# A change to a kernel

A Trainium2 kernel in Tile. Each change is traced through the code before it is run; then its result is given, and at the end why.

## The inputs

From the reference program:

~~~python
kernel_name = 'mk_adaln_d1_jaxref_r4_f38356'
_drawn_inputs = setup_inputs
def setup_inputs(seed: int=0):
    np.random.seed(seed)
    _w = jnp.asarray
    def _L0_attn_setup():
        import jax, jax.numpy as jnp
        import numpy as np
        HEADS = 16
        DIM_HEAD = 64
        SCALE = DIM_HEAD ** (-0.5)
        key = jax.random.key(seed)
        k1, k2, k3 = jax.random.split(key, 3)
        B, N, D = (4, 1024, 256)
        inner = HEADS * DIM_HEAD
        x = jax.random.normal(k1, (B, N, D), dtype=jnp.float32)
        w_qkv = jax.random.normal(k2, (D, 3 * inner), dtype=jnp.float32) * D ** (-0.5)
        w_out = jax.random.normal(k3, (inner, D), dtype=jnp.float32) * inner ** (-0.5)
        b_out = jnp.zeros((D,), dtype=jnp.float32)
        return {'x': x, 'w_qkv': w_qkv, 'w_out': w_out, 'b_out': b_out}
    _L0_attn_in = _L0_attn_setup()
    def _L0_ffn_setup():
        import jax, jax.numpy as jnp
        import numpy as np
        B, S, F, E, K = (4, 256, 256, 8, 2)
        H = 4 * F
        key = jax.random.key(seed)
        ks = jax.random.split(key, 7)
        def xavier(k, shape):
            fan_in, fan_out = (shape[-2], shape[-1])
            scale = jnp.sqrt(6.0 / (fan_in + fan_out))
            return jax.random.uniform(k, shape, jnp.float32, -scale, scale)
        return {'x': jax.random.normal(ks[0], (B, S, F), jnp.float32), 'Wg': xavier(ks[1], (F, E)), 'bg': jnp.zeros((E,), jnp.float32), 'W1': xavier(ks[2], (E, F, H)), 'b1': jnp.zeros((E, H), jnp.float32), 'W2': xavier(ks[3], (E, H, F)), 'b2': jnp.zeros((E, F), jnp.float32)}
    _L0_ffn_in = _L0_ffn_setup()
    _L0_c = _w((lambda *s: np.random.randn(*s).astype(np.float32) * 0.05)(1, 256))
    _L0_wmod = _w((lambda *s: np.random.randn(*s).astype(np.float32) * 0.05)(256, 6 * 256) * 256 ** (-0.5))
    _d = {'L0_attn_x': _L0_attn_in['x'], 'L0_attn_w_qkv': _L0_attn_in['w_qkv'], 'L0_attn_w_out': _L0_attn_in['w_out'], 'L0_attn_b_out': _L0_attn_in['b_out'], 'L0_ffn_Wg': _L0_ffn_in['Wg'], 'L0_ffn_bg': _L0_ffn_in['bg'], 'L0_ffn_W1': _L0_ffn_in['W1'], 'L0_ffn_b1': _L0_ffn_in['b1'], 'L0_ffn_W2': _L0_ffn_in['W2'], 'L0_ffn_b2': _L0_ffn_in['b2'], 'L0_c': _L0_c, 'L0_wmod': _L0_wmod}
    _x0 = _d['L0_attn_x']
    _d['L0_attn_x'] = jax.random.normal(jax.random.fold_in(jax.random.key(seed), 1), (1, 4096, 256), dtype=_x0.dtype)
    del _x0
    return _d
def setup_inputs(seed=0):
    import zlib
    import numpy as np
    out = dict(_drawn_inputs(seed))
    spreads = {'L0_attn_b_out': (0.0, 0.32),
     'L0_ffn_bg': (0.0, 0.504),
     'L0_ffn_b1': (0.0, 0.512),
     'L0_ffn_b2': (0.0, 0.417)}
    factors = {}
    for name, (base, spread) in spreads.items():
        noise = np.random.default_rng([zlib.crc32(name.encode()), seed]).standard_normal(out[name].shape)
        drawn = base * np.exp(spread * noise) if base else spread * noise
        out[name] = jnp.asarray(drawn.astype(out[name].dtype))
    for name, factor in factors.items():
        out[name] = (out[name] * factor).astype(out[name].dtype)
    return out
~~~

## The kernel

This version passes the check below. Parts that the changes do not touch are left out, as marked.

~~~python
from contextlib import ExitStack
from types import SimpleNamespace
import concourse.bass as bass
import concourse.tile as tile
from concourse import mybir
from concourse.masks import make_identity
from concourse._compat import with_exitstack
from concourse.ap import dram_disjoint_views
from concourse.bass import IndirectOffsetOnAxis, ds
FP = mybir.dt.float32
I32 = mybir.dt.int32
ENG = mybir.EngineType
AF = mybir.ActivationFunctionType
ALU = mybir.AluOpType
AX = mybir.AxisListType
P = 128
EPS = 1e-5
HEADS = 16
DH = 64
TPC = 4
BLK = 256
BT = BLK // P
class InOrder:
    def __init__(self, tc, engine):
        self.tc, self.engine, self.last = tc, engine, None
    def __getattr__(self, name):
        def call(*args, **kwargs):
            ins = getattr(self.engine, name)(*args, **kwargs)
            if self.last is not None:
# ... lines 30 to 32 left out
                self.tc.add_manual_dep(ins.ins, self.last.ins.name, order, reason="issue order")
# ... lines 34 to 53 left out
):
    nc = tc.nc
    dve, act, pool = (InOrder(tc, eng) for eng in (nc.vector, nc.scalar, nc.gpsimd))
    on = SimpleNamespace(pe=nc.tensor, dve=dve, act=nc.scalar, pool=nc.gpsimd, sp=nc.sync)
    _, N, D = x.shape
    INNER = HEADS * DH
    E, _, H = w1.shape
    KB = D // P
    HB = H // P
    PAIRS = HEADS // 2
    CH = TPC * P
    NCH = N // CH
    NT = N // P
    PPB = 4
# ... lines 68 to 80 stand in the diff
    ov = out[0].rearrange("(c p t) d -> c p t d", p=P, t=TPC)
    const = ctx.enter_context(tc.tile_pool(name="const", bufs=1))
    small = ctx.enter_context(tc.tile_pool(name="small", bufs=4))
    ident = const.tile([P, P], FP, tag="ident", name="ident")
    make_identity(nc, ident)
# ... lines 86 to 90 left out
    xs = [const.tile([P, TPC, D], FP, tag=f"x{i}", name=f"x{i}") for i in range(NCH)]
    hT = [const.tile([P, KB, CH], FP, tag=f"hT{i}", name=f"hT{i}") for i in range(NCH)]
    mv = const.tile([P, NT, 2], FP, tag="mv", name="mv")
    rstd = const.tile([P, NT], FP, tag="rstd", name="rstd")
# ... lines 95 to 97 left out
    weff = const.tile([P, KB, D + E], FP, tag="weff", name="weff")
    gate_w = const.tile([P, KB, 32], FP, tag="gate_w", name="gate_w")
    gate_c = const.tile([P, 2, 1, E], FP, tag="gate_c", name="gate_c")
    raw = const.tile([P, NT, E], FP, tag="raw", name="raw")
# ... lines 102 to 108 stand in the diff
    nc.gpsimd.memset(before, 1.0)
    nc.gpsimd.affine_select(
        before, before, pattern=[[1, P]], compare_op=ALU.is_gt, fill=0.0, base=0, channel_multiplier=-1
    )
    token = const.tile([P, NCH, TPC], I32, tag="token", name="token")
    nc.gpsimd.iota(token, pattern=[[CH, NCH], [1, TPC]], base=0, channel_multiplier=TPC)
    PADS = 1
    pad = const.tile([P, 1, PADS, ROW], FP, tag="pad", name="pad")
# ... lines 117 to 119 left out
    for lo, hi, base, step in (
        (0, EARLY, 0, 1),
        (EARLY, EARLY + PAIRED, 0, BT),
        (EARLY + PAIRED, NB, BT * PAIRED, 1),
        (NB, NB + E, 0, 1),
    ):
# ... lines 126 to 128 left out
    unit_no, exp_no = nums[:, :NB], nums[:, NB:]
# ... lines 130 to 136 left out
    region = const.tile([P, 1, E], FP, tag="region", name="region")
    nc.vector.tensor_scalar(region[:, 0, :], exp_no, float(N), None, ALU.mult)
    def transpose_chunk(pool, tag: str, src, i: int, col_scale: int, col_shift: int, plain):
        for kb in range(KB):
# ... lines 141 to 157 left out
    with tc.tile_pool(name="attn", bufs=1) as attn, tc.tile_pool(
        name="ps_w", bufs=2, space=bass.MemoryType.PSUM
    ) as ps_w:
        KA = NT - NCH
# ... lines 162 to 188 left out
        spare = qs_t[2].rearrange("p q w -> p (q w)")
# ... lines 190 to 197 left out
        wv = ka[0:KB]
        wvT = [ka[2 + z].rearrange("p (q f) -> p q f", f=D) for z in range(2)]
# ... lines 200 to 206 left out
        for half in range(2):
            cols = slice(half * 512, (half + 1) * 512)
# ... lines 209 to 221 left out
        nc.gpsimd.dma_start(bg_bc, bg.rearrange("(o e) -> o e", o=1).partition_broadcast(P))
        pads_v = routed.rearrange("(z g p r) w -> z p g (r w)", p=P, r=PADS, g=8)
        for z in range(E * N // (8 * P * PADS)):
# ... lines 225 to 231 stand in the diff
                nc.tensor.matmul(
                    pw[:, half * 512 : (half + 1) * 512],
                    hT[i][:, kb, t * P : (t + 1) * P],
                    w[:, kb, half * 512 : (half + 1) * 512],
# ... lines 236 to 238 left out
        with tc.tile_pool(name="ps_t", bufs=4, space=bass.MemoryType.PSUM) as ps_t:
# ... lines 240 to 411 left out
        with tc.tile_pool(name="ps_c", bufs=1, space=bass.MemoryType.PSUM) as ps_c:
            groups = [list(range(q, min(q + PPB, PAIRS))) for q in range(0, PAIRS, PPB)]
            pctx = [
                ps_c.tile([P, PPB, HW], FP, tag=f"c{g}", name=f"pctx{g}")
# ... lines 416 to 420 left out
            zeros = pad[0:1, 0, 0:1, :P]
            for acc in pctx:
                nc.tensor.matmul(
                    acc, zeros[:, 0, :], zeros[:, :, :HW].to_broadcast([1, PPB, HW]),
                    start=True, stop=False,
# ... lines 426 to 431 stand in the diff
            def exponents(s: int):
                n = order[s]
                ek = k_tile(n)
                qs, qv = split(s)
                pq = ps_w.tile([P, INNER], FP, tag="w", name="pq")
                for half in range(2):
# ... lines 438 to 444 left out
                act.activation(qv, qv, AF.Exp, scale=SCALE)
                (dve if s % 4 == 3 else pool).tensor_tensor(ek, ek, nk_bc, ALU.add)
                act.activation(ek, ek, AF.Exp)
            def softmax(s: int):
                _, qv = split(s)
# ... lines 450 to 456 stand in the diff
                    for j, q in enumerate(pairs):
                        for h in range(2):
                            nc.tensor.matmul(
                                pctx[g][h * DH : (h + 1) * DH, j, :],
                                ek[:, q * P + h * DH : q * P + (h + 1) * DH],
# ... lines 462 to 465 left out
            def after_context(s: int):
# ... lines 467 to 470 left out
                elif n < KB:
                    nc.sync.dma_start(wv[n], qkv_v[:, n, 2 * INNER :])
                elif n == 6:
                    nc.gpsimd.memset(ctxn, 0.0)
            nc.sync.dma_start(wo, w_out.rearrange("(q p) f -> p q f", p=P))
            for s in range(NT + LAG):
                if s < NT:
# ... lines 478 to 504 stand in the diff
                nc.vector.reciprocal(zr[:, q0 : q0 + nq, :], pctx[g][:, :nq, DH:HW])
                for hh in range(2):
                    r = slice(hh * DH, (hh + 1) * DH)
                    nc.vector.tensor_tensor(
                        ctxn[r, q0 : q0 + nq, r],
                        pctx[g][r, :nq, :DH],
# ... lines 511 to 524 left out
            for kb in range(KB):
                pw = ps_w.tile([P, D], FP, tag="w", name="pw")
                for q in range(PAIRS):
                    nc.tensor.matmul(
                        pw,
                        wvT[q // 4][:, q % 4, kb * P : (kb + 1) * P],
                        m_sb[q // 4][:, q % 4, :],
                        start=(q == 0),
                        stop=(q == PAIRS - 1),
# ... lines 534 to 546 stand in the diff
                ins.ins, other.ins, reason="the early blocks hold rows of the first chunks only"
            )
        mine.append(ins)
    residual_psum = ExitStack()
    ps_r = residual_psum.enter_context(
        tc.tile_pool(name="ps_r", bufs=3, space=bass.MemoryType.PSUM)
    )
    ps_s = residual_psum.enter_context(
# ... lines 555 to 574 stand in the diff
            for kb in range(KB):
                on.pe.transpose(
                    turned[:, fb, kb * P : (kb + 1) * P], weff[:, kb, fb * P : (fb + 1) * P], ident
                )
        weff_t = table.tile([P, KB, D], FP, tag="weff_t", name="weff_t")
        on.act.activation(weff_t, turned, AF.Identity)
        def rest():
            pw = ps_s.tile([P, KB, E], FP, tag="s", name="pwg")
            for kb in range(KB):
                for fb in range(KB):
                    on.pe.matmul(
                        pw[:, kb, :], weff_t[:, fb, kb * P : (kb + 1) * P], gate_w[:, fb, :E],
                        start=(fb == 0), stop=(fb == KB - 1),
                    )
# ... lines 589 to 619 stand in the diff
        def variance(self):
            t = self.tiles
            on.dve.tensor_scalar(rstd[:, t], mv[:, t, 1], EPS, None, ALU.add)
# ... lines 623 to 642 stand in the diff
            self.n0, self.nt = chunks[0] * TPC, len(chunks) * TPC
            self.full = [P, self.nt, E]
        def per_token(self, name):
            return gate.tile([P, GT, 1], FP, tag=name, name=name)[:, : self.nt, :]
        def per_expert(self, name):
            return gate.tile([P, GT, E], FP, tag=name, name=name)[:, : self.nt, :]
        def first_greatest(self, hot, src, name):
            best = self.per_token(f"{name}_best")
            on.dve.tensor_reduce(best, src, AX.X, ALU.max)
            on.dve.tensor_tensor(hot, src, best.to_broadcast(self.full), ALU.is_equal)
# ... lines 653 to 672 stand in the diff
            self.prob = prob = self.per_expert("prob")
            on.dve.tensor_tensor(
                prob, raw[:, tiles, :], later[:, tiles, :] if added is None else added, ALU.add
            )
            on.dve.tensor_tensor(
                prob, prob, rstd[:, tiles].unsqueeze(2).to_broadcast(full), ALU.mult
            )
            on.dve.tensor_tensor(prob, prob, gate_c[:, 0].to_broadcast(full), ALU.add)
            top = self.per_token("top")
            on.dve.tensor_reduce(top, prob, AX.X, ALU.max)
            on.dve.tensor_tensor(prob, prob, top.to_broadcast(full), ALU.subtract)
        def power(self):
            on.act.activation(self.prob, self.prob, AF.Exp)
        def choose(self):
            full, prob = self.full, self.prob
            tot = self.per_token("tot")
# ... lines 689 to 699 stand in the diff
            self.first_greatest(self.hots[:, 1], rest, "hot2")
            self.both = self.per_expert("both")
            on.dve.tensor_tensor(self.both, self.hots[:, 0], self.hots[:, 1], ALU.add)
        def places(self):
            self.pp = psum_of("pp", GT, E)[:, : self.nt, :]
            on.pe.matmul(self.pp, before, self.both, start=True, stop=False)
            for t in range(self.nt - 1):
                on.pe.matmul(
                    self.pp[:, t + 1 :, :],
                    ones,
                    self.both[:, t : t + 1, :].to_broadcast([P, self.nt - 1 - t, E]),
                    start=False,
                    stop=False,
# ... lines 713 to 730 stand in the diff
            on.dve.tensor_tensor(seen[:, 0, :], seen[:, 0, :], self.here, ALU.add)
            of_hot = gate.tile([P, 2, GT, E], FP, tag="of_hot", name="of_hot")[:, :, :nt, :]
# ... lines 733 to 759 stand in the diff
        i = flat(f"{name}_i", dtype=I32)
        f = flat(f"{name}_f")
        on.dve.tensor_scalar(f, src, float(add), None, ALU.add)
        on.dve.tensor_copy(i, f)
        on.dve.tensor_scalar(i, i, shift, None, ALU.arith_shift_right)
        on.dve.tensor_copy(dst, i)
    def running(dst, src, name):
        wide = table.tile([P, E, E], FP, tag=f"{name}_w", name=f"{name}_w")
        on.dve.tensor_tensor(wide, src.unsqueeze(1).to_broadcast([P, E, E]), upto, ALU.mult)
        on.dve.tensor_reduce(dst, wide, AX.X, ALU.add)
    def counts(name):
        pn = psum_of(f"p{name}", 1, E)[:, 0, :]
        on.pe.matmul(pn, ones, seen[:, 0, :], start=True, stop=True)
# ... lines 773 to 779 stand in the diff
        def of(x):
            return x.unsqueeze(1).to_broadcast(wide)
        own = table.tile(wide, FP, tag=f"{name}_own", name=f"{name}_own")
        tmp = table.tile(wide, FP, tag=f"{name}_tmp", name=f"{name}_tmp")
        info = table.tile([P, 2, nb], FP, tag=f"{name}_info", name=f"{name}_info")
        on.dve.tensor_tensor(own, fb, of(lo), ALU.is_ge)
# ... lines 786 to 792 stand in the diff
        if kinds == 1:
            on.dve.tensor_copy(mine[:, b0 : b0 + nb, :], own)
        else:
            on.dve.tensor_tensor(
                mine[:, b0 : b0 + nb, :], own[:, :, :E], own[:, :, E:], ALU.add
            )
        of_expert = tmp[:, :, :E]
        on.dve.tensor_tensor(
            of_expert,
            mine[:, b0 : b0 + nb, :],
            exp_no.unsqueeze(1).to_broadcast([P, nb, E]),
            ALU.mult,
        )
        on.dve.tensor_reduce(info[:, 1, :], of_expert, AX.X, ALU.add)
        on.dve.tensor_copy(where[:, :, b0 : b0 + nb], info)
# ... lines 808 to 821 stand in the diff
        lo, hi, base = flat("lo2", 2 * E), flat("hi2", 2 * E), flat("base2", 2 * E)
        two, bottom = flat("two"), flat("bottom", 1)
        whole(units, cnt, 7, P - 1, "units")
        on.dve.tensor_tensor(units, units, taken[:, 0, :], ALU.subtract)
        whole(pairs, units, 1, 0, "pairs")
# ... lines 827 to 832 left out
        on.dve.tensor_scalar(hi[:, E:], hi[:, E:], bottom, None, ALU.add)
        on.dve.tensor_tensor(lo[:, E:], hi[:, E:], single, ALU.subtract)
        on.dve.scalar_tensor_tensor(
            base[:, :E], taken[:, 0, :], float(P), region[:, 0, :], ALU.mult, ALU.add
        )
# ... lines 838 to 887 stand in the diff
            where[0:1, 0, b : b + 1], engines=[ENG.SP], min_val=0, max_val=E * N - nt * P,
            skip_runtime_bounds_check_because=IN_RANGE,
        )
        e = nc.values_load(
# ... lines 892 to 898 stand in the diff
        xg = xpool.tile([P, BT, ROW], FP, tag="xg", name="xg")
        ins = on.sp.dma_start(
            xg[:, :nt, :], routed[ds(first, nt * P), :].rearrange("(j p) w -> p j w", p=P)
# ... lines 902 to 908 stand in the diff
        return xg, w1_sb, b1_sb, w2_sb, b2_sb
    def prepare(b: int, xg):
        nt = tiles_of(b)
        xT = bpool.tile([P, KB, BLK], FP, tag="xT", name="xT")
        for kb in range(KB):
# ... lines 914 to 918 left out
            on.act.activation(
                xT[:, kb, : nt * P], pt[:, : nt * P], AF.Identity,
                bias=mod_sb[:, 2, kb : kb + 1], scale=mod_sb[:, 3, kb : kb + 1],
            )
        return xT
    def weights_of(b: int, xg):
        nt = tiles_of(b)
        who = npool.tile([P, BT], I32, tag="who", name="who")
# ... lines 927 to 935 left out
    def hidden(b: int, xT, b1_sb, w1_sb):
        rows = tiles_of(b) * P
# ... lines 938 to 952 left out
    def project(b: int, gl, w2_sb, b2_sb, who, gs):
        ys = []
        for j in range(tiles_of(b)):
            py = ps_b.tile([P, D], FP, tag="b", name="py")
            for hb in range(HB):
                on.pe.matmul(
                    py,
                    gl[:, hb, j * P : (j + 1) * P],
                    w2_sb[:, hb, :],
                    start=(hb == 0),
                    stop=(hb == HB - 1),
                )
# ... lines 965 to 976 stand in the diff
        done = []
        for j in range(len(ys)):
            ins = on.pool.indirect_dma_start(
                acc[:, j, :], None, out[0], IndirectOffsetOnAxis(ap=who[:, j : j + 1], axis=0),
# ... lines 981 to 986 stand in the diff
                out[0], IndirectOffsetOnAxis(ap=who[:, j : j + 1], axis=0), acc[:, j, :], None,
                bounds_check=N - 1, oob_is_err=False,
            )
            for i, other in done:
                if i != j:
                    tc.declare_no_dep(
# ... lines 993 to 998 stand in the diff
    def psum_of(name: str, *shape):
        if ps_a is None:
# ... lines 1001 to 1078 stand in the diff
    assert sorted(order_of) == list(range(NB))
    pending = None
    loads[1] = load(1)
    xT = prepare(0, loads[0][0])
    for s, b in enumerate(order_of):
        if s == EARLY:
            on.pe, on.dve, on.act, on.sp = nc.tensor, nc.vector, nc.scalar, nc.sync
        xg, w1_sb, b1_sb, w2_sb, b2_sb = loads.pop(b)
        if s + 2 < NB:
            loads[order_of[s + 2]] = load(order_of[s + 2])
        gl = hidden(b, xT, b1_sb, w1_sb)
        if s + 1 < NB:
            xT = prepare(order_of[s + 1], loads[order_of[s + 1]][0])
# ... lines 1092 to 1109 stand in the diff
]
_OUTS = [((1, 4096, 256), "float32")]
def kernel(**inputs):
# ... lines 1113 to 1119 left out
    for name in _INS:
        a = _np.ascontiguousarray(inputs[name])
        arrays[f"in_{name}_dram"] = a
        args.append(nc.dram_tensor(f"in_{name}_dram", a.shape, _mybir.dt.from_np(a.dtype), kind="ExternalInput").ap())
    for i, (shape, dtype) in enumerate(_OUTS):
        dt = _mybir.dt.from_np(_np.dtype(dtype))
        args.append(nc.dram_tensor(f"out_{i}_dram", shape, dt, kind="ExternalOutput").ap())
# ... lines 1127 to 1131 left out
~~~

## The check

Each version is built for the chip and then run in the instruction-level simulator with its race detector on. The run must end, and the outputs must be finite and agree with the reference within bounds. A version can fail by a data race, a semaphore race, a deadlock, NaN or inf, wrong values, a read of memory that it has not written, or a refusal by the build. The simulator fills memory that was never written with NaN and refuses most reads of bytes that still belong to an earlier tile. Tile gives a tile its slot at its first write; tiles of one tag take their slots in the order in which the code first writes them, while other ready work may be reordered; a deadlock over slots is found when the kernel is built.

## Change 1, to the kernel above

~~~diff
--- before.py
+++ after.py
@@ -68,13 +68,13 @@
     HW = DH + 1
     CW = 2 * HW
     SCALE = DH ** (-0.5)
-    FIRST = 2
-    EARLY = 9
+    FIRST = 3
+    EARLY = 5
     PAIRED = 27
     NB = EARLY + PAIRED + E
-    assert 2 * FIRST * CH - E * (P - 1) > (EARLY - 1) * P
-    assert 2 * N // P + E - 1 <= EARLY + 2 * PAIRED + E
-    GT = 2 * TPC
+    assert 2 * FIRST * CH - E * (BLK - 1) > (EARLY - 1) * BLK
+    assert 2 * N // P + E - 1 <= BT * (EARLY + PAIRED) + E
+    GT = 3 * TPC
     ROW = D + E + 8
     NOWHERE = 1 << 20
     xv = x[0].rearrange("(c p t) d -> c p t d", p=P, t=TPC)
@@ -102,7 +102,6 @@
     gab_bc = const.tile([P, D], FP, tag="gab_bc", name="gab_bc")
     bg_bc = const.tile([P, 1, E], FP, tag="bg_bc", name="bg_bc")
     routed = tc.dram_tile([E * N, ROW], FP, name="routed")
-    early_y = tc.dram_tile([(EARLY + 1) * P, D], FP, name="early_y")
     b1_d = tc.dram_tile([E, P, HB], FP, name="b1_d")
     b2_d = tc.dram_tile([E, D], FP, name="b2_d")
     before = const.tile([P, P], FP, tag="before", name="before")
@@ -225,7 +224,6 @@
             nc.sync.dma_start(
                 pads_v[z], pad.rearrange("p o r w -> p o (r w)").to_broadcast([P, 8, PADS * ROW])
             )
-        nc.sync.dma_start(early_y[EARLY * P :, :], pad[:, 0, 0, :D])
         def project_half(pw, n: int, half: int, w):
             i, t = divmod(n, TPC)
             for kb in range(KB):
@@ -426,6 +424,16 @@
                 )
             order = list(range(KA, NT)) + list(range(KA))
             LAG = 3
+            def turn_wv(q: int):
+                pv = ps_c.tile([P, 2, D], FP, tag="b", name="pv")
+                for j in range(2):
+                    for kb in range(KB):
+                        nc.tensor.transpose(
+                            pv[:, j, kb * P : (kb + 1) * P],
+                            wv[kb][:, (q + j) * P : (q + j + 1) * P],
+                            ident,
+                        )
+                nc.scalar.activation(wvT[q // 4][:, q % 4 : q % 4 + 2, :], pv, AF.Identity)
             def split(s: int):
                 qs = qs_t[s % NQ]
                 return qs, qs.rearrange("p q (h w) -> p q h w", w=HW)[:, :, :, :DH]
@@ -450,7 +458,7 @@
                 qsum = small.tile([P, PAIRS, 2, 1], FP, tag="qsum", name="qsum")
                 dve.tensor_reduce(qsum, qv, AX.X, ALU.add)
                 dve.reciprocal(qsum, qsum)
-                pool.tensor_tensor(qv, qv, qsum.to_broadcast([P, PAIRS, 2, DH]), ALU.mult)
+                (pool if s < NT - 2 else dve).tensor_tensor(qv, qv, qsum.to_broadcast([P, PAIRS, 2, DH]), ALU.mult)
             def add_context(s: int):
                 ek, qs = k_tile(order[s]), qs_t[s % NQ]
                 for g, pairs in enumerate(groups):
@@ -478,27 +486,16 @@
                     exponents(s)
                 if 1 <= s <= NT:
                     softmax(s - 1)
+                if s in (NT - 2, NT - 1, NT + 1, NT + 2):
+                    turn_wv({NT - 2: 0, NT - 1: 2, NT + 1: 4, NT + 2: 6}[s])
                 if s >= LAG:
                     add_context(s - LAG)
                     after_context(s - LAG)
-                    n = order[s - LAG]
-                    if n < KA and s % 2:
-                        i = n // 2
-                        if i < NCH:
-                            pool.tensor_tensor(
-                                xs[i], xs[i], gab_bc.unsqueeze(1).to_broadcast([P, TPC, D]), ALU.add
-                            )
-                    if n in (8, 10, 12, 14):
-                        q = n - 8
-                        pv = ps_c.tile([P, 2, D], FP, tag="b", name="pv")
-                        for j in range(2):
-                            for kb in range(KB):
-                                nc.tensor.transpose(
-                                    pv[:, j, kb * P : (kb + 1) * P],
-                                    wv[kb][:, (q + j) * P : (q + j + 1) * P],
-                                    ident,
-                                )
-                        nc.scalar.activation(wvT[q // 4][:, q % 4 : q % 4 + 2, :], pv, AF.Identity)
+                    i, rest = divmod(order[s - LAG], 3)
+                    if i < NCH and rest == 0:
+                        pool.tensor_tensor(
+                            xs[i], xs[i], gab_bc.unsqueeze(1).to_broadcast([P, TPC, D]), ALU.add
+                        )
             zr = small.tile([P, PAIRS, 1], FP, tag="zr", name="zr")
             for g, pairs in enumerate(groups):
                 nq, q0 = len(pairs), pairs[0]
@@ -534,13 +531,16 @@
                     )
                 nc.vector.tensor_tensor(weff[:, kb, :D], pw, ga_bc, ALU.mult)
     gate = ctx.enter_context(tc.tile_pool(name="gate", bufs=2))
+    rowpool = ctx.enter_context(tc.tile_pool(name="row", bufs=4))
     table = ctx.enter_context(tc.tile_pool(name="table", bufs=1))
-    wpool = ctx.enter_context(tc.tile_pool(name="experts", bufs=3))
+    w1_pool = ctx.enter_context(tc.tile_pool(name="w1", bufs=3))
+    w2_pool = ctx.enter_context(tc.tile_pool(name="w2", bufs=4))
     xpool = ctx.enter_context(tc.tile_pool(name="inputs", bufs=4))
     npool = ctx.enter_context(tc.tile_pool(name="numbers", bufs=10))
     bpool = ctx.enter_context(tc.tile_pool(name="block", bufs=2))
     lists = dram_disjoint_views(routed, 2 * NT)
     early_loads, later_sends = [], []
+    early_adds, later_stores = [], []
     def apart(ins, mine, others):
         for other in others:
             tc.declare_no_dep(
@@ -555,20 +555,19 @@
         tc.tile_pool(name="ps_s", bufs=2, space=bass.MemoryType.PSUM)
     )
     later = table.tile([P, NT, E], FP, tag="later", name="later")
-    def residual(i: int, cols: int):
-        pair = []
-        for t in range(TPC):
-            if t % 2 == 0:
-                pair.append(ps_r.tile([P, 2, 512], FP, tag="r", name="po"))
+    def residual(i: int, half: int, cols: int):
+        po = ps_r.tile([P, 2, 512], FP, tag="r", name="po")
+        for z in range(2):
+            t = 2 * half + z
             for kb in range(KB):
                 on.pe.matmul(
-                    pair[-1][:, t % 2, :cols],
+                    po[:, z, :cols],
                     hT[i][:, kb, t * P : (t + 1) * P],
                     weff[:, kb, :cols],
                     start=(kb == 0),
                     stop=(kb == KB - 1),
                 )
-        return pair
+        return po
     def attention_logits():
         turned = ps_s.tile([P, KB, D], FP, tag="s", name="turned")
         for fb in range(KB):
@@ -589,31 +588,35 @@
             on.dve.tensor_copy(weff[:, :, D:], pw)
         return rest
     def first_logits():
-        pl = ps_s.tile([P, FIRST * TPC, E], FP, tag="s", name="pl")
-        for n in range(FIRST * TPC):
-            i, t = divmod(n, TPC)
+        pl = ps_s.tile([P, TPC, E], FP, tag="s", name="pl")
+        for t in range(TPC):
             for kb in range(KB):
                 on.pe.matmul(
-                    pl[:, n, :], hT[i][:, kb, t * P : (t + 1) * P], weff[:, kb, D:],
+                    pl[:, t, :], hT[0][:, kb, t * P : (t + 1) * P], weff[:, kb, D:],
                     start=(kb == 0), stop=(kb == KB - 1),
                 )
         return pl
     def parked(i: int):
         return hT[i].rearrange("p kb (z d) -> p (kb z) d", d=D)
+    def keep_logits(i: int, half: int, po):
+        n = i * TPC + 2 * half
+        on.act.activation(later[:, n : n + 2, :], po[:, :, D : D + E], AF.Identity)
     def park(i: int):
-        for h, po in enumerate(residual(i, D + E)):
-            n = i * TPC + 2 * h
-            on.act.activation(parked(i)[:, 2 * h : 2 * h + 2, :], po[:, :, :D], AF.Identity)
-            on.act.activation(later[:, n : n + 2, :], po[:, :, D : D + E], AF.Identity)
-    def add(i: int, pair=None):
-        if pair is None:
-            on.dve.tensor_tensor(xs[i], xs[i], parked(i), ALU.add)
-        else:
-            for h, po in enumerate(pair):
-                two = xs[i][:, 2 * h : 2 * h + 2, :]
-                on.dve.tensor_tensor(two, two, po[:, :, :D], ALU.add)
+        for half in range(2):
+            po = residual(i, half, D + E)
+            on.act.activation(
+                parked(i)[:, 2 * half : 2 * half + 2, :], po[:, :, :D], AF.Identity
+            )
+            keep_logits(i, half, po)
+    def add_half(i: int, half: int, po):
+        two = xs[i][:, 2 * half : 2 * half + 2, :]
+        on.dve.tensor_tensor(two, two, po[:, :, :D], ALU.add)
+    def chunk_stats(i: int):
         for t in range(TPC):
             stats(i, t)
+    def add(i: int):
+        on.dve.tensor_tensor(xs[i], xs[i], parked(i), ALU.add)
+        chunk_stats(i)
     class Norm:
         def __init__(self, *chunks):
             self.tiles = slice(chunks[0] * TPC, (chunks[-1] + 1) * TPC)
@@ -623,20 +626,39 @@
         def root(self):
             t = self.tiles
             on.act.activation(rstd[:, t], rstd[:, t], AF.Sqrt)
+        def iterate(self):
+            v, y = mv[:, self.tiles, 1], rstd[:, self.tiles]
+            bits = [
+                table.tile([P, NT], I32, tag=f"bits{z}", name=f"bits{z}")[:, self.tiles]
+                for z in range(2)
+            ]
+            var, z = (x.bitcast(FP) for x in bits)
+            on.dve.tensor_scalar(var, v, EPS, None, ALU.add)
+            on.dve.tensor_scalar(bits[1], bits[0], 1, None, ALU.arith_shift_right)
+            on.dve.tensor_scalar(
+                y.bitcast(I32), bits[1], -1.0, float(0x5F3759DF), ALU.mult, ALU.add
+            )
+            for _ in range(4):
+                on.dve.tensor_tensor(z, y, y, ALU.mult)
+                on.dve.scalar_tensor_tensor(z, z, -0.5, var, ALU.mult, ALU.mult)
+                on.dve.scalar_tensor_tensor(y, z, 1.5, y, ALU.add, ALU.mult)
+            self.shifts()
         def finish(self):
             t = self.tiles
             on.dve.reciprocal(rstd[:, t], rstd[:, t])
+            self.shifts()
+        def shifts(self):
+            t = self.tiles
             on.dve.scalar_tensor_tensor(
                 shift[:, t], mv[:, t, 0], -1.0, rstd[:, t], ALU.mult, ALU.mult
             )
     shift = table.tile([P, NT], FP, tag="shift", name="shift")
     def store(i: int):
-        on.sp.dma_start(ov[i], xs[i])
+        ins = on.sp.dma_start(ov[i], xs[i])
+        if i >= FIRST:
+            apart(ins, later_stores, early_adds)
     seen = table.tile([P, 1, E], FP, tag="seen", name="seen")
     nc.vector.memset(seen, 0.0)
-    NF = FIRST * TPC
-    early_hots = table.tile([P, 2, NF, E], FP, tag="early_hots", name="early_hots")
-    early_dest = table.tile([P, 2, NF, 1], FP, tag="early_dest", name="early_dest")
     class Route:
         def __init__(self, *chunks):
             self.chunks = chunks
@@ -653,20 +675,22 @@
             on.dve.tensor_tensor(hot, hot, rank.to_broadcast(self.full), ALU.mult)
             on.dve.tensor_reduce(best, hot, AX.X, ALU.max)
             on.dve.tensor_tensor(hot, hot, best.to_broadcast(self.full), ALU.is_equal)
-        def rows(self):
-            self.row = gate.tile([P, GT, ROW], FP, tag="row", name="row")[:, : self.nt, :]
-            for c, i in enumerate(self.chunks):
-                rows = self.row[:, c * TPC : (c + 1) * TPC, :]
+        def begin_rows(self):
+            self.row = []
+            for i in self.chunks:
+                row = rowpool.tile([P, TPC, ROW], FP, tag="row", name="row")
                 on.pool.tensor_copy(
-                    rows[:, :, D + E :].bitcast(I32),
+                    row[:, :, D + E :].bitcast(I32),
                     token[:, i, :].unsqueeze(2).to_broadcast([P, TPC, ROW - D - E]),
                 )
-                for t in range(TPC):
-                    n = i * TPC + t
-                    on.act.activation(
-                        rows[:, t, :D], xs[i][:, t, :], AF.Identity,
-                        bias=shift[:, n : n + 1], scale=rstd[:, n : n + 1],
-                    )
+                self.row.append(row)
+        def rows(self, c: int = 0):
+            for t in range(TPC):
+                n = self.n0 + c * TPC + t
+                on.act.activation(
+                    self.row[c][:, t, :D], xs[self.chunks[c]][:, t, :], AF.Identity,
+                    bias=shift[:, n : n + 1], scale=rstd[:, n : n + 1],
+                )
         def distances(self, added=None):
             full = self.full
             tiles = slice(self.n0, self.n0 + self.nt)
@@ -689,11 +713,7 @@
             on.dve.tensor_reduce(tot, prob, AX.X, ALU.add)
             on.dve.reciprocal(tot, tot)
             on.dve.tensor_tensor(prob, prob, tot.to_broadcast(full), ALU.mult)
-            if self.n0 < FIRST * TPC:
-                self.hots = early_hots[:, :, self.n0 : self.n0 + self.nt, :]
-            else:
-                self.hots = gate.tile([P, 2, GT, E], FP, tag="hots", name="hots")
-                self.hots = self.hots[:, :, : self.nt, :]
+            self.hots = gate.tile([P, 2, GT, E], FP, tag="hots", name="hots")[:, :, : self.nt, :]
             self.first_greatest(self.hots[:, 0], prob, "hot1")
             rest = self.per_expert("rest")
             on.dve.scalar_tensor_tensor(rest, self.hots[:, 0], -4.0, prob, ALU.mult, ALU.add)
@@ -713,18 +733,23 @@
                 )
             on.pe.matmul(self.pp, ones, seen.to_broadcast(self.full), start=False, stop=True)
         def weigh(self):
-            sel = self.row[:, :, D : D + E]
+            sel = self.prob
             tot = self.per_token("tot2")
             on.dve.tensor_tensor(sel, self.prob, self.both, ALU.mult)
             on.dve.tensor_reduce(tot, sel, AX.X, ALU.add)
             on.dve.tensor_scalar(tot, tot, 1e-8, None, ALU.add)
             on.dve.reciprocal(tot, tot)
-            on.dve.tensor_tensor(sel, sel, tot.to_broadcast(self.full), ALU.mult)
+            for c, row in enumerate(self.row):
+                tiles = slice(c * TPC, (c + 1) * TPC)
+                on.dve.tensor_tensor(
+                    row[:, :, D : D + E], sel[:, tiles, :],
+                    tot[:, tiles, :].to_broadcast([P, TPC, E]), ALU.mult,
+                )
             self.here = gate.tile([P, E], FP, tag="here", name="here")
             on.dve.tensor_reduce(
                 self.here, self.both.rearrange("p t e -> p e t"), AX.X, ALU.add
             )
-        def send(self):
+        def aim(self):
             nt = self.nt
             place = self.per_expert("place")
             on.dve.tensor_tensor(place, self.pp, region.to_broadcast(self.full), ALU.add)
@@ -733,27 +758,29 @@
             on.dve.tensor_tensor(
                 of_hot, self.hots, place.unsqueeze(1).to_broadcast([P, 2, nt, E]), ALU.mult
             )
-            if self.n0 < FIRST * TPC:
-                dest = early_dest[:, :, self.n0 : self.n0 + nt, :]
-            else:
-                dest = gate.tile([P, 2, GT, 1], FP, tag="dest", name="dest")[:, :, :nt, :]
+            dest = gate.tile([P, 2, GT, 1], FP, tag="dest", name="dest")[:, :, :nt, :]
             on.dve.tensor_reduce(dest, of_hot, AX.X, ALU.add)
-            dest_i = gate.tile([P, 2, GT], I32, tag="dest_i", name="dest_i")[:, :, :nt]
-            on.dve.tensor_copy(dest_i, dest[:, :, :, 0])
-            for t in range(nt):
+            self.dest = gate.tile([P, 2, GT], I32, tag="dest_i", name="dest_i")[:, :, :nt]
+            on.dve.tensor_copy(self.dest, dest[:, :, :, 0])
+        def send(self):
+            for t in range(self.nt):
                 for k in range(2):
                     ins = on.pool.indirect_dma_start(
                         lists[(self.n0 + t) * 2 + k],
-                        IndirectOffsetOnAxis(ap=dest_i[:, k, t : t + 1], axis=0),
-                        self.row[:, t, :],
+                        IndirectOffsetOnAxis(ap=self.dest[:, k, t : t + 1], axis=0),
+                        self.row[t // TPC][:, t % TPC, :],
                         None,
                     )
                     if self.chunks[0] >= FIRST:
                         apart(ins, later_sends, early_loads)
+        def rest(self):
+            self.places()
+            self.weigh()
+            self.aim()
+            self.send()
     mine = table.tile([P, NB, E], FP, tag="mine", name="mine")
     where = table.tile([P, 2, NB], I32, tag="where", name="where")
     taken = table.tile([P, 1, E], FP, tag="taken", name="taken")
-    early_lo = table.tile([P, 1, E], FP, tag="early_lo", name="early_lo")
     def flat(name, n=E, dtype=FP):
         return table.tile([P, n], dtype, tag=name, name=name)
     def whole(dst, src, shift: int, add: int, name):
@@ -773,7 +800,7 @@
         cnt = flat(name)
         on.dve.tensor_copy(cnt, pn)
         return cnt
-    def lookup(b0: int, nb: int, first, lo, hi, base, kinds: int, name):
+    def lookup(b0: int, nb: int, first, lo, hi, base, rows: int, kinds: int, name):
         K = kinds * E
         wide = [P, nb, K]
         fb = first.unsqueeze(2).to_broadcast(wide)
@@ -786,7 +813,7 @@
         on.dve.tensor_tensor(tmp, fb, of(hi), ALU.is_lt)
         on.dve.tensor_tensor(own, own, tmp, ALU.mult)
         on.dve.tensor_tensor(tmp, fb, of(lo), ALU.subtract)
-        on.dve.tensor_scalar(tmp, tmp, float(P), None, ALU.mult)
+        on.dve.tensor_scalar(tmp, tmp, float(rows), None, ALU.mult)
         on.dve.tensor_tensor(tmp, tmp, of(base), ALU.add)
         on.dve.tensor_tensor(tmp, tmp, own, ALU.mult)
         on.dve.tensor_reduce(info[:, 0, :], tmp, AX.X, ALU.add)
@@ -808,14 +835,14 @@
     def early_table():
         cnt = counts("cnt1")
         nfull, lo, hi = flat("nfull"), flat("lo1"), flat("hi1")
-        whole(nfull, cnt, 7, 0, "nfull")
+        whole(nfull, cnt, 8, 0, "nfull")
         running(hi, nfull, "hi1")
         on.dve.tensor_tensor(lo, hi, nfull, ALU.subtract)
         on.dve.tensor_scalar(lo, lo, float(EARLY), None, ALU.min)
         on.dve.tensor_scalar(hi, hi, float(EARLY), None, ALU.min)
         on.dve.tensor_tensor(taken[:, 0, :], hi, lo, ALU.subtract)
-        on.dve.tensor_copy(early_lo[:, 0, :], lo)
-        lookup(0, EARLY, unit_no[:, :EARLY], lo, hi, region[:, 0, :], 1, "t1")
+        on.dve.tensor_scalar(taken[:, 0, :], taken[:, 0, :], float(BT), None, ALU.mult)
+        lookup(0, EARLY, unit_no[:, :EARLY], lo, hi, region[:, 0, :], BLK, 1, "t1")
     def late_table():
         cnt = counts("cnt2")
         units, pairs, single = flat("units"), flat("pairs"), flat("single")
@@ -838,50 +865,13 @@
         on.dve.scalar_tensor_tensor(
             base[:, E:], two, float(P), base[:, :E], ALU.mult, ALU.add
         )
-        lookup(EARLY, NB - EARLY, unit_no[:, EARLY:NB], lo, hi, base, 2, "t2")
-    early_i = table.tile([P, 2, NF], I32, tag="early_i", name="early_i")
-    def early_places():
-        full = [P, 2, NF, E]
-        wide = gate.tile(full, FP, tag="of_hot", name="early_w")
-        end, shift = (
-            table.tile([P, 2, NF, 1], FP, tag=f"early_{x}", name=f"early_{x}") for x in "es"
-        )
-        limit = table.tile([P, 1, E], FP, tag="limit", name="limit")
-        start = table.tile([P, 1, E], FP, tag="start", name="start")
-        on.dve.scalar_tensor_tensor(limit, taken, float(P), region, ALU.mult, ALU.add)
-        on.dve.scalar_tensor_tensor(start, early_lo, float(-P), region, ALU.mult, ALU.add)
-        for x, of in ((end, limit), (shift, start)):
-            on.dve.tensor_tensor(
-                wide, early_hots, of.unsqueeze(1).to_broadcast(full), ALU.mult
-            )
-            on.dve.tensor_reduce(x, wide, AX.X, ALU.add)
-        on.dve.tensor_tensor(end, early_dest, end, ALU.is_lt)
-        on.dve.tensor_tensor(shift, early_dest, shift, ALU.subtract)
-        on.dve.scalar_tensor_tensor(shift, shift, float(-EARLY * P), end, ALU.add, ALU.mult)
-        on.dve.tensor_scalar(shift, shift, float(EARLY * P), None, ALU.add)
-        on.dve.tensor_copy(early_i, shift[:, :, :, 0])
-    def early_got(c: int, k: int):
-        return parked(FIRST + 2 * c + k)
-    def early_gather(c: int, k: int):
-        for t in range(TPC):
-            on.pool.indirect_dma_start(
-                early_got(c, k)[:, t, :], None, early_y,
-                IndirectOffsetOnAxis(ap=early_i[:, k, c * TPC + t : c * TPC + t + 1], axis=0),
-            )
-    def early_sum(c: int):
-        on.pool.tensor_tensor(early_got(c, 0), early_got(c, 0), early_got(c, 1), ALU.add)
-    def early_add(c: int):
-        on.pool.dma_start(xs[c], ov[c])
-        on.pool.tensor_tensor(xs[c], xs[c], early_got(c, 0), ALU.add)
-        on.pool.dma_start(ov[c], xs[c])
+        lookup(EARLY, NB - EARLY, unit_no[:, EARLY:NB], lo, hi, base, P, 2, "t2")
     w1_v = w1.rearrange("e (kb p) h -> e p kb h", p=P)
     w2_v = w2.rearrange("e (hb p) f -> e p hb f", p=P)
     IN_RANGE = "the table holds rows and experts that exist"
-    accs = [table.tile([P, BT, D], FP, tag=f"acc{z}", name=f"acc{z}") for z in range(2)]
-    for acc in accs:
-        nc.gpsimd.memset(acc, 0.0)
+    accs = [parked(0)[:, BT * z : BT * (z + 1), :] for z in range(2)]
     def tiles_of(b: int):
-        return BT if EARLY <= b < EARLY + PAIRED else 1
+        return BT if b < EARLY + PAIRED else 1
     def load(b: int):
         nt = tiles_of(b)
         first = nc.values_load(
@@ -892,7 +882,7 @@
             where[0:1, 1, b : b + 1], engines=[ENG.SP], min_val=0, max_val=E - 1,
             skip_runtime_bounds_check_because=IN_RANGE,
         )
-        w1_sb = wpool.tile([P, KB, H], FP, tag="w1", name="w1_sb")
+        w1_sb = w1_pool.tile([P, KB, H], FP, tag="w1", name="w1_sb")
         on.sp.dma_start(w1_sb, w1_v[ds(e, 1)].squeeze(0))
         b1_sb = xpool.tile([P, HB], FP, tag="b1", name="b1_sb")
         on.sp.dma_start(b1_sb, b1_d[ds(e, 1)].squeeze(0))
@@ -902,7 +892,7 @@
         )
         if b < EARLY:
             apart(ins, early_loads, later_sends)
-        w2_sb = wpool.tile([P, HB, D], FP, tag="w2", name="w2_sb")
+        w2_sb = w2_pool.tile([P, HB, D], FP, tag="w2", name="w2_sb")
         on.sp.dma_start(w2_sb, w2_v[ds(e, 1)].squeeze(0))
         b2_sb = xpool.tile([P, D], FP, tag="b2", name="b2_sb")
         on.sp.dma_start(b2_sb, b2_d[ds(e, 1)].squeeze(0).partition_broadcast(P))
@@ -965,12 +955,10 @@
             y = xpool.tile([P, D], FP, tag=f"y{j}", name="y")
             on.dve.scalar_tensor_tensor(y, py, gs[:, j : j + 1], gb_bc, ALU.mult, ALU.mult)
             on.dve.scalar_tensor_tensor(y, b2_sb, gs[:, j : j + 1], y, ALU.mult, ALU.add)
-            if b < EARLY:
-                on.sp.dma_start(early_y[b * P : (b + 1) * P, :], y)
             ys.append(y)
         return ys
     n_added = 0
-    def add_to_out(ys, who):
+    def add_to_out(b: int, ys, who):
         nonlocal n_added
         acc = accs[n_added % len(accs)]
         n_added += 1
@@ -981,6 +969,8 @@
                 bounds_check=N - 1, oob_is_err=False,
             )
             done.append((j, ins))
+            if b < EARLY:
+                apart(ins, early_adds, later_stores)
         for j, y in enumerate(ys):
             on.pool.tensor_tensor(acc[:, j, :], acc[:, j, :], y, ALU.add)
             ins = on.pool.indirect_dma_start(
@@ -993,6 +983,8 @@
                         ins.ins, other.ins, reason="a token is at most once among an expert's rows"
                     )
             done.append((j, ins))
+            if b < EARLY:
+                apart(ins, early_adds, later_stores)
     on.pe, on.dve, on.act, on.pool, on.sp = (
         InOrder(tc, e) for e in (nc.tensor, nc.vector, nc.scalar, nc.gpsimd, nc.sync)
     )
@@ -1001,78 +993,73 @@
             return ps_s.tile([P, *shape], FP, tag="s", name=name)
         return ps_a.tile([P, *shape], FP, tag="a", name=name)
     def table_for(func):
-        on.act.activation(spare, spare, func)
-    spare = table.tile([P, 1], FP, tag="spare", name="spare")
+        on.act.activation(spare[:, 1:], spare[:, :1], func)
+    spare = table.tile([P, 2], FP, tag="spare", name="spare")
     nc.vector.memset(spare, 1.0)
     ps_a = None
-    first, second = Route(0), Route(1)
-    n0, n1, n23, n47 = Norm(0), Norm(1), Norm(2, 3), Norm(4, 5, 6, 7)
+    routes = [Route(0), Route(1), Route(2), Route(3, 4), Route(5, 6, 7)]
+    norms = [Norm(*r.chunks) for r in routes]
     table_for(AF.Sqrt)
     more_columns = attention_logits()
-    po0 = residual(0, D)
-    more_columns()
-    po1 = residual(1, D)
-    add(0, po0)
-    n0.variance()
-    n0.root()
+    for half in range(2):
+        po = residual(0, half, D)
+        if half == 0:
+            more_columns()
+        add_half(0, half, po)
+    second = [residual(1, half, D + E) for half in range(2)]
     pl = first_logits()
-    add(1, po1)
-    n1.variance()
-    n1.root()
-    table_for(AF.Exp)
-    n0.finish()
-    n1.finish()
-    first.distances(pl[:, :TPC, :])
-    first.power()
-    first.rows()
-    second.distances(pl[:, TPC:, :])
-    second.power()
-    park(2)
-    second.rows()
-    first.choose()
-    first.places()
-    first.weigh()
-    first.send()
-    park(3)
-    second.choose()
-    second.places()
-    second.weigh()
-    second.send()
+    chunk_stats(0)
+    for i, (r, norm) in enumerate(zip(routes[:FIRST], norms)):
+        norm.variance()
+        norm.root()
+        table_for(AF.Exp)
+        norm.finish()
+        r.distances(pl if i == 0 else None)
+        r.begin_rows()
+        r.power()
+        r.rows()
+        if i == 0:
+            for half in range(2):
+                add_half(1, half, second[half])
+                keep_logits(1, half, second[half])
+        park(i + 2)
+        r.choose()
+        r.rest()
+        store(i)
+        if i == 0:
+            chunk_stats(1)
+        elif i == 1:
+            add(2)
     early_table()
-    for i in range(4, NCH):
+    for i in range(FIRST + 2, NCH):
         park(i)
     loads = {0: load(0)}
-    r23, r45, r67 = Route(2, 3), Route(4, 5), Route(6, 7)
-    add(2)
+    r34, norm = routes[3], norms[3]
     add(3)
-    n23.variance()
-    n23.root()
-    n23.finish()
+    add(4)
+    norm.variance()
+    norm.root()
     table_for(AF.Exp)
-    r23.distances()
-    r23.power()
-    r23.rows()
+    norm.finish()
+    r34.distances()
+    r34.begin_rows()
+    r34.power()
+    r34.rows(0)
+    r34.rows(1)
+    r34.choose()
+    r34.rest()
     residual_psum.close()
     ps_a = ctx.enter_context(tc.tile_pool(name="ps_a", bufs=5, space=bass.MemoryType.PSUM))
     ps_b = ctx.enter_context(tc.tile_pool(name="ps_b", bufs=3, space=bass.MemoryType.PSUM))
+    last = routes[4]
     steps = {
-        (0, 1): [r23.choose, r23.places, r23.weigh, r23.send],
-        (0, 2): [lambda: add(4), lambda: add(5)],
-        (1, 2): [lambda: add(6), lambda: add(7), n47.variance],
-        (2, 1): [n47.root, n47.finish],
-        (2, 2): [r45.distances, r67.distances, r45.rows],
-        (3, 1): [r45.power, r67.power, r45.choose, r45.places, r45.weigh, r45.send],
-        (3, 2): [r67.rows],
-        (4, 1): [r67.choose, r67.places, r67.weigh, r67.send],
-        (5, 1): [late_table],
-        (6, 2): [early_places] + [lambda i=i: store(i) for i in range(0, 4)],
-        (7, 2): [lambda i=i: store(i) for i in range(4, NCH)],
+        (0, 1): [lambda i=i: add(i) for i in last.chunks] + [norms[4].iterate, last.distances],
+        (1, 1): [last.power, last.begin_rows, lambda: last.rows(0), lambda: last.rows(1), last.choose],
+        (1, 2): [last.rest],
+        (2, 1): [lambda: last.rows(2), late_table],
+        (2, 2): [lambda: store(3), lambda: store(4)],
+        (3, 2): [lambda: store(5), lambda: store(6), lambda: store(7)],
     }
-    for z in range(4):
-        steps[EARLY + 2 + z, 3] = [lambda z=z: early_gather(*divmod(z, 2))]
-    for c in range(FIRST):
-        steps[EARLY + 6 + c, 3] = [lambda c=c: early_sum(c)]
-        steps[EARLY + 8 + 4 * c, 3] = [lambda c=c: early_add(c)]
     order_of = list(range(EARLY)) + list(range(EARLY, EARLY + 3))
     for j in range(E):
         order_of += [EARLY + 3 + 3 * j + z for z in range(3)] + [EARLY + PAIRED + j]
@@ -1092,18 +1079,13 @@
         for step in steps.get((s, 1), []):
             step()
         who, gs = weights_of(b, xg)
-        if pending is not None:
-            ys = project(*pending)
-            for step in steps.get((s, 2), []):
-                step()
-            if pending[0] >= EARLY:
-                add_to_out(ys, pending[-2])
-        for step in steps.get((s, 2), []) if pending is None else []:
+        ys = project(*pending) if pending is not None else None
+        for step in steps.get((s, 2), []):
             step()
-        for step in steps.get((s, 3), []):
-            step()
+        if ys is not None:
+            add_to_out(pending[0], ys, pending[-2])
         pending = (b, gl, w2_sb, b2_sb, who, gs)
-    add_to_out(project(*pending), pending[-2])
+    add_to_out(pending[0], project(*pending), pending[-2])
 _INS = [
     "L0_attn_x", "L0_attn_w_qkv", "L0_attn_w_out", "L0_attn_b_out", "L0_ffn_Wg", "L0_ffn_bg",
     "L0_ffn_W1", "L0_ffn_b1", "L0_ffn_W2", "L0_ffn_b2", "L0_c", "L0_wmod",
~~~

### Trace

1. Inventory of the diff.
   - Constants: FIRST 3, EARLY 5, early blocks of BLK rows, GT 12.
   - DRAM tile `early_y` and its pad DMA are removed.
   - `turn_wv` moves the wv transposes (tag "b" in ps_c) to s = 30, 31, 33 and 34.
   - The qsum multiply goes to DVE for the last two tiles, and the gab addition follows n divisible by 3.
   - Pools: `rowpool` (4 bufs), w1 (3), w2 (4).
   - `residual` is split by halves (ps_r), and `first_logits` covers chunk 0 only (ps_s).
   - Norm gains `iterate`, and `store` declares no-dep against the early adds.
   - Route now has `begin_rows`, `rows(c)`, `weigh` through prob, `aim`, `send` and `rest`.
   - `lookup` takes `rows`. `accs` alias hT[0]. `add_to_out` also serves early blocks.
   - The startup sequence and the `steps` dictionary are rewritten.

2. Constants. First assert: 2*3*512 - 8*255 = 1032 > 4*256 = 1024. Second: 64 + 7 = 71 <= 2*32 + 8 = 72. NB = 5 + 27 + 8 = 40. `order_of` gives 0..4, 5..7, then 8..31 interleaved with 32..39, which is 40 distinct blocks. Both asserts and the sorted check pass.

3. Are wv and wvT ready for `turn_wv`? KA = 32 - 8 = 24, so `order` is 24..31, 0..23. The wv loads start in `after_context` for n = 0 and 1, at positions 8 and 9, thus s = 11 and 12. The first transpose is at s = 30. wvT lives in ka[2] and ka[3], whose tiles are consumed at s = 13 and 14. The loop reaches s = 34, so all four q values 0, 2, 4, 6 run. The order is closed by `if s in (NT - 2, NT - 1, NT + 1, NT + 2)`.

4. Gab addition: n = 0, 3, ..., 21 gives i = 0..7 once each; n from 24 gives i >= 8 and is skipped. Each xs[i] gets the bias once.

5. PSUM at startup. ps_r holds 3 slots of 2 banks and ps_s 2 slots, 8 banks in all. First writes of tag "r": chunk 0 half 0, chunk 0 half 1, chunk 1 half 0, chunk 1 half 1. The fourth needs the first slot, whose only reader is `add_half(0, 0, po)` on DVE, traced earlier and not waiting on later PE work. `park(2)` follows `add_half(1, ...)` and `keep_logits(1, ...)`, so the slots free up. `more_columns()` runs before the D + E residuals of chunk 1 and before `first_logits`, so weff[:, :, D:] is written.

6. Logits and stats of the first chunks. Route 1 reads `later` tiles 4..7, written by `keep_logits(1, ...)` at i = 0, and `chunk_stats(1)` ends that trip. Route 2 uses `park(2)` from i = 0 and `add(2)` at the end of i = 1. At i = 2 `park(4)` runs; 5, 6, 7 follow the early table. Routes 3, 4 have `add(3)` and `add(4)` first. Sources are in place.

7. `accs` in hT[0]: `parked(0)` is [P, 4, 256], and the two slices are disjoint. hT[0] was written and its last readers are residual(0) and `first_logits`. No `park(0)` exists. Rows that the bounds check skips leave finite older values, so dropping the memset does not expose unwritten bytes.

8. `iterate`: `var` aliases bits[0], `z` aliases bits[1]. bits[1] = bits[0] >> 1, then y = magic - bits[1], computed in fp32, which the Trainium skill says VectorE uses for integers (exact only below 2^24). The seed is off by a few dozen units in the integer, and four Newton steps remove that. `z` is overwritten only after y is formed. The values are sound.

9. `store` no-dep: stores i >= 3 hold tokens of chunks 3 and up, while early blocks contain rows of chunks 0..2 only. Full 256-row blocks come from `whole(nfull, cnt, 8, 0, ...)`, counted before route 3 adds to `seen`. Stores 0..2 keep their dependency. The rows are disjoint.

10. Loads of late blocks. At s = 3 `load(order_of[5])` reads `where` column 5. `late_table` sits in step (2, 1), earlier. `taken` is scaled by BT = 2, so it is in units of 128 as `base` needs. Fine.

11. Are the rows of the last route complete when sent? `last` = Route(5, 6, 7), nt = 12, n0 = 20. Trip s = 1, step 1: `last.power, last.begin_rows, lambda: last.rows(0), lambda: last.rows(1), last.choose`. `begin_rows` allocates three row tiles and writes only `row[:, :, D + E :]`, columns 264..271. `rows(0)` writes columns 0..255 of row[0] and `rows(1)` of row[1]. Nothing yet writes columns 0..255 of row[2].

12. Trip s = 1, step 2: `(1, 2): [last.rest]`. `rest` calls places, weigh, aim, send. `weigh` writes `row[:, :, D : D + E]` of all three tiles, columns 256..263. `send` loops t = 0..11:
    - t = 0 sends row[0][:, 0, :], complete.
    - t = 7 sends row[1][:, 3, :], complete.
    - t = 8 sends `self.row[t // TPC][:, t % TPC, :]` = row[2][:, 0, :], all 272 columns. Columns 0..255 have no writer so far.
    - t = 11 is the same with row[2][:, 3, :].

    The missing writer is `lambda: last.rows(2)` under (2, 1), run at s = 2, after the send of s = 1. Can Tile reorder to repair it? Dependencies follow the traced order: the activation of `rows(2)` overwrites bytes that the indirect DMA reads, so it is held behind the DMA as a write after read.

13. What do those columns hold? rowpool has 4 slots. First writes of tag "row": chunk 0 is number 0, chunk 1 is 1, chunk 2 is 2, chunks 3 and 4 are 3 and 4, chunks 5, 6, 7 are 5, 6, 7. With four slots, number 7 takes a slot released by an earlier row tile (in rotation that of number 3, chunk 3). Columns 0..255 of it still belong to the earlier tile. The check refuses such a read. Were the read allowed, chunk 7's tokens would carry another chunk's normalized activations, hence wrong values.

14. Can row slots deadlock? Numbers 5, 6 and 7 wait on sends of earlier routes, queued earlier on the pool. No cycle shows.

15. Space. w2 gains 8 KiB, the old acc tiles return 4 KiB, the row storage stays at 17,408 bytes, and GT adds about 2 to 3 KiB in gate. The total cannot be formed, as several const and pool lines are left out, so a refusal for space stays a small possibility.

16. Weighing. The fault of steps 11 to 13 is certain on every schedule: the send for chunk 7 is traced before the only write of 256 of its 272 columns. It should be met while the simulator runs the t = 8 scatter, before any output comparison. Placement, loads, PSUM and stores all close. The forecast is a refused read of bytes still belonging to an earlier row tile, with wrong values only as the secondary form.

Verdict before the run: it reads memory that it has not written, or goes out of bounds (chance of passing: 3 in 100).

### Result

The version read memory that it had not written, or went out of bounds.

~~~text
RuntimeError: Attempt to read data for sbuf tensor row_2909 (id: 320) accessed memory that's potentially conflicting with
  - row_2575 (line 681, id: 265)
~~~

## Trying a fix

Steps 11 to 13 found it. `row_2909` is the tile read, evidently the third row tile of `Route(5, 6, 7)`; `row_2575` is the conflicting earlier tile, and line 681 is its `rowpool.tile` call. `last.rest` must follow `last.rows(2)`.

~~~diff
--- before.py
+++ after.py
@@ -1056,6 +1056,6 @@
         (0, 1): [lambda i=i: add(i) for i in last.chunks] + [norms[4].iterate, last.distances],
         (1, 1): [last.power, last.begin_rows, lambda: last.rows(0), lambda: last.rows(1), last.choose],
-        (1, 2): [last.rest],
-        (2, 1): [lambda: last.rows(2), late_table],
+            (1, 2): [lambda: last.rows(2), last.rest],
+            (2, 1): [late_table],
         (2, 2): [lambda: store(3), lambda: store(4)],
         (3, 2): [lambda: store(5), lambda: store(6), lambda: store(7)],
~~~

The four activations for chunk 7 now precede its sends, so columns 0..255 of the third row tile have a writer that each scatter waits for. Their inputs are ready from trip 0, and `begin_rows` has already claimed the slot, so the pool count and space do not change. `late_table` still follows `rest` and precedes the load of block 5. The remaining risk is a fault hidden until now, in the early additions or the stores declared independent. Chance of passing: 84 in 100.

The patched version passed the check.

The run confirms the order: the patched version passed, which also covers the early additions and independent stores on these inputs; it was not run on a chip. The patch cures the fault, since all four activations for chunk 7 precede the sends that read them. It gives up deferring `last.rows(2)` to trip 2. Another mend, in the same `steps` table, is to move `last.rest` into (2, 1), between `last.rows(2)` and `late_table`; no run tested that.

## Why change 1 failed

The deciding rule is the stated check's refusal to read bytes that still belong to an earlier tile. Tile keeps the traced order between a read and a write of the same bytes, unless the kernel declares no dependency between them, so here a writer traced after a read cannot supply it. Before the change, `rows` was one call covering every chunk of a route, and `r67.rows` at (3, 2) came before `r67.send` at (4, 1).

By the code a chip would be harmed too: chunk 7's rows would be sent to their right places with the slot's older activations in columns 0 to 255 (not run).

The trace in hindsight. The forecast was right. Steps 11 to 13 decided it, and the message confirms the refused read of an earlier row tile.

Recounted: 3072 - 2040 = 1032 > 1024; 71 <= 72; row storage 4*4*272*4 = 17,408 bytes, as before; scatter t = 8 gives row[2].

The first result already settled the space doubt of step 15 and the deadlock doubt of step 14, since the version was built and reached a read of a row tile. The pass of the patched version adds the disjoint stores of step 9 and the integer seed of step 8, as far as the race detector and the bounds test them on these inputs. Step 3 rests partly on left-out lines of `after_context` and the definition of `ka`; step 15 admits its total cannot be formed. The trace named no second fault, and the patched version showed none.

To carry over. When a stage is split into callbacks, list for every range of a tile that a later instruction reads which callback writes it, and check that the write is traced before the read. A partial write gives the tile its slot but leaves the earlier tile's bytes elsewhere in it.
